# A change to a kernel

A Trainium2 kernel in raw Bass. Each change is traced through the code before it is run; then its result is given, and at the end why.

## The inputs

The reference program's inputs, by name, type and shape:

~~~text
x: float32 [32, 64, 512]
ctx_768: float32 [32, 512, 384]
mask_BxS2_bf1: bool [32, 512]
L0_xattn_Wq: float32 [512, 512]
L0_xattn_Wk: float32 [384, 512]
L0_xattn_Wv: float32 [384, 512]
L0_xattn_Wo: float32 [512, 512]
L0_attn_wq: float32 [512, 512]
L0_attn_wk: float32 [512, 512]
L0_attn_wv: float32 [512, 512]
L0_attn_wo: float32 [512, 512]
L0_ffn_w_router: float32 [512]
L0_ffn_W1: float32 [512, 2048]
L0_ffn_b1: float32 [2048]
L0_ffn_W2: float32 [2048, 512]
L0_ffn_b2: float32 [512]
~~~

## The kernel

This version passes the check below. Parts that the changes do not touch are left out, as marked.

~~~python
from contextlib import ExitStack
import numpy as np
import concourse.bass as bass
from concourse import mybir
F32 = mybir.dt.float32
F32R = mybir.dt.float32r
U8 = mybir.dt.uint8
ALU = mybir.AluOpType
ACT = mybir.ActivationFunctionType
AX_X = mybir.AxisListType.X
P = 128
HEADS = 16
# ... lines 13 to 24 left out
def perceiver_layer(nc, x, ctxT, mask, wq, wk, wv, wo, aq, ak, av, ao, router, w1, b1, w2, b2,
                    cos_tab, sin_tab, causal, same_in, before_in, slot_in, out):
    B, SQ, D = x.shape
    _, C, SK = ctxT.shape
    HD = D // HEADS
    DT, CT, KT = D // P, C // P, SK // P
    G = B * SQ // P
    BPG = P // SQ
    CH = 4
    NCH = G // CH
    PAIRS = HEADS // 2
    SCALE = float(HD) ** -0.5
# ... lines 37 to 39 left out
    with stack:
        def sem(name):
            return stack.enter_context(nc.semaphore(name))
        s_stood = sem("stood")
        def settle(eng):
            eng.sem_inc(s_stood, 1)
        psum = stack.enter_context(nc.psum_tensor("psum", [P, 8, 512], F32))
        bank = [psum[:, i, :] for i in range(8)]
        def at_least(eng, sem, value):
            if not isinstance(value, int) or value > 0:
                eng.wait_ge(sem, value)
        always = Map(nc, nc.sbuf_base)
        tok = always("tok", [P, G, D], F32)
# ... lines 53 to 58 left out
        mv3, rs3 = always("mv3", [P, G, 2], F32), always("rs3", [P, G], F32)
        base = always.at
        m = Map(nc, base)
        wk_h, wk_l = m("wk_h", [P, CT, D], F32R), m("wk_l", [P, CT, D], F32R)
        wv_h, wv_l = m("wv_h", [P, CT, D], F32R), m("wv_l", [P, CT, D], F32R)
        wo_at = m.at
        wo_h, wo_l = m("wo_h", [P, DT, D], F32R), m("wo_l", [P, DT, D], F32R)
        after_xw = m.at
        wq_r = m("wq_r", [P, DT, D], F32)
        wq_h, wq_l = m("wq_h", [P, DT, D], F32R), m("wq_l", [P, DT, D], F32R)
        wk_r, wv_r = m("wk_r", [P, CT, D], F32), m("wv_r", [P, CT, D], F32)
        wo_r = m("wo_r", [P, DT, D], F32)
        xn = m("xn", [P, CH, D], F32)
        xnT_h, xnT_l = m("xnT_h", [P, DT, CH * P], F32R), m("xnT_l", [P, DT, CH * P], F32R)
        end1 = m.at
        s_w = [sem(f"p1_wq{k}") for k in range(DT)]
        s_wkv = [sem(f"p1_w{i}") for i in range(3)]
        s_x0 = [sem(f"p1_x0_{t}") for t in range(CH)]
        s_x = [sem(f"p1_x{i}") for i in range(NCH)]
        s_id = sem("p1_id")
        s_eps = sem("p1_eps")
        s_st, s_var, s_sd, s_rs, s_xn = sem("p1_st"), sem("p1_var"), sem("p1_sd"), sem("p1_rs"), sem("p1_xn")
        s_tr, s_hi, s_lo, s_q, s_qe = sem("p1_tr"), sem("p1_hi"), sem("p1_lo"), sem("p1_q"), sem("p1_qe")
        s_wh, s_wl = sem("p1_wh"), sem("p1_wl")
        s_pw = sem("p1_pw")
# ... lines 84 to 92 stand in the diff
        rsum, rinv = m("rsum", [P, 4], F32), m("rinv", [P, 4], F32)
        assert m.at >= end1, (m.at, end1)
        qz_h, qz_l = m("qz_h", [P, 2, DT, 2, SQ], F32R), m("qz_l", [P, 2, DT, 2, SQ], F32R)
        mask8 = m("mask8", [P, BPG, SK], U8)
        mbias = m("mbias", [P, BPG, SK], F32)
        ctx_at = m.at
        ctx_r = m("ctx_r", [P, CT, SK], F32)
# ... lines 100 to 105 stand in the diff
        s_xr = sem("p2_xres")
        s_z = sem("p2_zero")
        s_cx = sem("p2_cx")
        s_qz = sem("p2_qz")
        s_qd = [sem(f"p2_qd{i}") for i in range(2)]
        s_kk = [sem(f"p2_kk{i}") for i in range(2)]
        s_mb = sem("p2_mb")
# ... lines 113 to 145 stand in the diff
                pe.wait_ge(s_cx, g * (2 * BPG) + 2 * b + 2)
            if not (first and k < 2):
                pe.wait_ge(s_KVl, g * SPT + k - 1)
            for c in range(CT):
                if KV_ORDER[k % TILES][0] == "K":
                    parts = ((wk_h, ctx_h), (wk_l, ctx_h), (wk_h, ctx_l))
                    ops = [(w[:, c, t * P:(t + 1) * P], y[:, b % 2, c, :]) for w, y in parts]
                else:
                    parts = ((ctx_h, wv_h), (ctx_h, wv_l), (ctx_l, wv_h))
                    ops = [(y[:, b % 2, c, t * P:(t + 1) * P], w[:, c, :]) for y, w in parts]
                for i, (stat, mov) in enumerate(ops):
                    ins = pe.matmul(kv_bank(k)[:], stat, mov, start=(c == 0 and i == 0),
                                    stop=(c == CT - 1 and i == PRODUCTS - 1))
            ins.then_inc(s_KV, 1)
        def pe_slot(pe, g, j, first=False, last=False, tail=False):
            s = g * SPT + j
            b, p = j // PAIRS, j % PAIRS
            if not tail:
                if p % 4 == 0:
                    pe.wait_ge(s_qz, g * (BPG * 16) + b * 16 + (p // 4 + 1) * 8)
                    pe.wait_ge(s_qd[p // 4], (g * BPG + b) * 32 + 32)
                if p % 2 == 0:
                    pe.wait_ge(s_kk[p // 2 % 2], moved(g, b * TILES + p) + 64)
                if not (first and j < 2):
                    pe.wait_ge(s_mx, s - 1)
                for q in (qz_h, qz_l):
                    ins = pe.matmul(S_bank[j % 2][:], q[:, p % 2, p // 2, :, :].rearrange("p a b -> p (a b)"),
                                    KK[:, p, :], start=(q is qz_h), stop=(q is qz_l))
# ... lines 174 to 181 stand in the diff
                        ins = pe.matmul(Wo_bank[:], o[:, n, :, :].rearrange("p a b -> p (a b)"), w[:, n, :],
                                        start=(n == 0 and i == 0), stop=(n == DT - 1 and i == PRODUCTS - 1))
                ins.then_inc(s_Wo, 1)
            if not (first and j == 0) and not (tail and j > 0):
                pe.wait_ge(s_pn, s)
                if not (first and j <= 2):
                    pe.wait_ge(s_Tl, s - 2)
                for kt in range(KT):
# ... lines 190 to 243 stand in the diff
            dve.bn_stats(st1[:], tok[:, bass.ds(g - 1, 1), :].rearrange("p a n -> p (a n)")).then_inc(s3_st, 1)
            dve.wait_ge(s3_st, g)
            settle(dve)
            dve.bn_aggr(mv1[:, 0, :], st1[:]).then_inc(s3_ag, 1)
            dve.wait_ge(s3_ag, g)
            dve.tensor_reduce(mv3[:, bass.ds(g - 1, 1), :].rearrange("p a n -> p (a n)"),
                              mv1[:].rearrange("p a n -> p n a"), AX_X, ALU.max).then_inc(s3_mv, 1)
        def layer_norm(dve, t):
            at_least(dve, s3_xn, t)
            dve.tensor_copy(cur[:, 0:2], mv3[:, bass.ds(t, 1), :].rearrange("p a b -> p (a b)"))
            dve.tensor_copy(cur[:, 2:3], rs3[:, bass.ds(t, 1)]).then_inc(s3_cu, 1)
            dve.wait_ge(s3_cu, t + 1)
            dve.tensor_scalar(xn3[:], tok[:, bass.ds(t, 1), :].rearrange("p a n -> p (a n)"), cur[:, 0:1],
                              cur[:, 2:3], ALU.subtract, ALU.mult).then_inc(s3_xn, 1)
        def dve_slot(dve, g, j, first=False, last=False, tail=False):
            s = g * SPT + j
            c = slice(j % 4, j % 4 + 1)
            if not tail:
                dve.wait_ge(s_S, s + 1)
                if not (first and j < 2):
                    dve.wait_ge(s_T, s - 1)
                if j % PAIRS == 0:
                    dve.wait_ge(s_mb, g * BPG + j // PAIRS + 1)
                settle(dve)
                dve.tensor_tensor_reduce(prob[:, j % 2, :], S_bank[j % 2][:], mbias[:, j // PAIRS, :], 1.0,
# ... lines 269 to 296 stand in the diff
            n = g * BPG + b
            if not (first and b == 0):
                sp.wait_ge(s_cx, n * 2)
            settle(sp)
            sp.dma_start(ctx_r[:], ctxT[bass.ds(n, 1), :, :].rearrange("a (t p) n -> p (a t) n", p=P))\
                .then_inc(s_raw, 16)
            if not first:
                sp.wait_ge(s_mb, n - 1)
            settle(sp)
            sp.dma_start(mask8[:, b % BPG, :], mask[bass.ds(n, 1), :].broadcast_to([P, SK])).then_inc(s_mraw[b % BPG], 16)
        def sp_keys(sp, g, k):
            sp.wait_ge(s_KVl, g * SPT + k + 1)
            t = KV_ORDER[k % TILES][1]
            settle(sp)
            for rows, part, place in ((UPPER, k_hi, KK[UPPER, 2 * t, :]), (LOWER, k_hi, KK[LOWER, 2 * t + 1, :]),
                                      (UPPER, k_lo, KK[LOWER, 2 * t, :]), (LOWER, k_lo, KK[UPPER, 2 * t + 1, :])):
                sp.dma_start(place.bitcast(F32), part[rows, t % 2, :].bitcast(F32)).then_inc(s_kk[t % 2], 16)
        def sp_queries(sp, g, b, half):
            sp.wait_ge(s_qz, (g * BPG + b) * 16 + half * 8 + 4)
            t = slice(2 * half, 2 * half + 2)
            settle(sp)
            for pl, rows, other in ((0, UPPER, LOWER), (1, LOWER, UPPER)):
                sp.dma_start(qz_h[other, pl, t, :, :].rearrange("p a b c -> p (a b c)").bitcast(F32),
                             qz_h[rows, pl, t, :, :].rearrange("p a b c -> p (a b c)").bitcast(F32))\
                    .then_inc(s_qd[half], 16)
        def sp_tile(sp, g, first, last):
            if not last:
# ... lines 324 to 330 left out
            if not first:
                sp.wait_ge(s_x1, g + 1)
            settle(sp)
            sp.dma_start(xres[:], xt[:, bass.ds(g, 1), :]).then_inc(s_xr, 16)
            if not last:
# ... lines 336 to 338 left out
            if not last:
# ... lines 340 to 343 left out
        def pool_ctx(pool, g, b, first):
            n = g * BPG + b
            pool.wait_ge(s_raw, n * 16 + 16)
            if not (first and b == 0):
                pool.wait_ge(s_qz, (n - 1) * 16 + 8)
            if not (first and b < 2):
                pool.wait_ge(s_KV, (n - 1) * TILES)
            settle(pool)
            pool.tensor_scalar(ctx_h[:, b % 2, :, :], ctx_r[:], 1.0, None, ALU.mult).then_inc(s_cx, 1)
            pool.wait_ge(s_cx, n * 2 + 1)
            settle(pool)
            pool.tensor_tensor(ctx_l[:, b % 2, :, :], ctx_r[:], ctx_h[:, b % 2, :, :].bitcast(F32),
                               ALU.subtract).then_inc(s_cx, 1)
        def pool_q(pool, g, b, half, first, last):
            n = g * BPG + b
            if not (first and b == 0):
                pool.wait_ge(s_S, n * PAIRS - 4 + 4 * half)
            qt = tok[:, bass.ds(g, 1), :].rearrange("p a (n b q) -> p (a n) b q", n=DT, b=BPG)
            t = slice(2 * half, 2 * half + 2)
            for low in (0, 1):
                for r in range(4):
                    rows = slice(r * HD, (r + 1) * HD)
                    src, dst = qt[rows, t, b, :], qz_h[rows, r // 2, t, r % 2, :]
                    if low or r:
                        pool.wait_ge(s_qz, n * 16 + half * 8 + 4 * low + r)
                    elif half == 0:
                        pool.wait_ge(s_mb, n + 1)
                    elif not last or b < BPG - 1:
                        pool.wait_ge(s_cx, n * 2 + 4)
                    settle(pool)
                    if low:
                        ins = pool.tensor_tensor(qz_l[rows, r // 2, t, r % 2, :], src, dst.bitcast(F32), ALU.subtract)
                    else:
                        ins = pool.tensor_copy(dst, src)
                    ins.then_inc(s_qz, 1)
        def pool_mask(pool, g, b, first):
            n = g * BPG + b
            pool.wait_ge(s_mraw[b], g * 16 + 16)
            if not first:
                pool.wait_ge(s_mx, (n - 1) * PAIRS)
            if not (first and b == 0):
# ... lines 385 to 398 stand in the diff
                tile(g, False, False)
            tile(G - 1, False, True)
        m = Map(nc, base)
        raw3 = m("raw3", [P, 3, DT, D], F32)
        assert m.at <= wo_at
        m = Map(nc, ctx_at)
        qw_h, qw_l = m("aq_h", [P, DT, D], F32R), m("aq_l", [P, DT, D], F32R)
        kw_h = m("ak_h", [P, DT, D], F32R)
        rope = m("rope", [P, 2, HD], F32)
        cmask = m("cmask", [P, SQ], F32)
        assert m.at <= ctx_end
        s3_w = [sem(f"p3_w{i}") for i in range(4)]
# ... lines 411 to 414 left out
        xn_at = PT_end - 4 * (D + 16)
        m = Map(nc, xn_at)
        cur = m("cur", [P, 3], F32)
        xn3 = m("xn3", [P, D], F32)
        xn_end = m.at
        assert m.at <= PT_end
        with nc.Block() as block:
            @block.sync
            def _(sp):
                for t in range(CH):
                    sp.dma_start(tok[:, t, :], xt[:, t, :]).then_inc(s_x0[t], 16)
                for c in range(1, NCH):
                    sp.dma_start(tok[:, c * CH:(c + 1) * CH, :], xt[:, c * CH:(c + 1) * CH, :]).then_inc(s_x[c], 16)
                for i, (r, w) in enumerate(((wk_r, wk), (wv_r, wv), (wo_r, wo))):
# ... lines 429 to 433 left out
            def _(pool):
# ... lines 435 to 441 left out
                def split(i, r, h, l):
# ... lines 443 to 445 left out
                    pool.tensor_tensor(l[:], r[:], h[:].bitcast(F32), ALU.subtract).then_inc(s_pw, 1)
# ... lines 447 to 457 left out
            def _(dve):
                def deviations(c):
                    for t in range(CH):
                        dve.wait_ge(s_x[c] if c else s_x0[t], 16)
                        dve.bn_stats(stats[:, t, :], tok[:, c * CH + t, :]).then_inc(s_st, 1)
# ... lines 463 to 470 left out
                def normalize(c):
                    if c >= 1:
                        dve.wait_ge(s_tr, DT * c)
                    for t in range(CH):
                        dve.tensor_scalar(xn[:, t, :], tok[:, c * CH + t, :], mv[:, t, 0:1], rstd[:, t:t + 1],
                                          ALU.subtract, ALU.mult).then_inc(s_xn, 1)
                def low(c, k):
                    dve.wait_ge(s_hi, DT * c + k + 1)
                    dve.tensor_tensor(xnT_l[:, k, :], bank[k][:], xnT_h[:, k, :].bitcast(F32),
                                      ALU.subtract).then_inc(s_lo, 1)
                deviations(0)
                normalize(0)
                for k in range(DT):
                    dve.wait_ge(s_wh, k + 1)
                    dve.tensor_tensor(wq_l[:, k, :], wq_r[:, k, :], wq_h[:, k, :].bitcast(F32),
                                      ALU.subtract).then_inc(s_wl, 1)
                    low(0, k)
                deviations(1)
                normalize(1)
                for c in range(1, NCH):
                    low(c, 0)
                    low(c, 1)
# ... lines 493 to 495 left out
                    low(c, 2)
                    low(c, 3)
            @block.scalar
            def _(act):
# ... lines 500 to 502 left out
                def deviation(c):
                    act.wait_ge(s_var, CH * (c + 1))
                    act.activation(rstd[:], mv[:, :, 1], ACT.Sqrt, bias=epsb[:]).then_inc(s_sd, 1)
                def high(c, k):
# ... lines 507 to 509 left out
                    act.activation(xnT_h[:, k, :], bank[k][:], ACT.Copy).then_inc(s_hi, 1)
                deviation(0)
                for k in range(DT):
                    act.wait_ge(s_w[k], 16)
                    act.activation(wq_h[:, k, :], wq_r[:, k, :], ACT.Copy).then_inc(s_wh, 1)
# ... lines 515 to 517 left out
                for c in range(NCH):
# ... lines 519 to 524 left out
                    for mt in range(DT):
                        act.activation(
                            tok[:, c * CH:(c + 1) * CH, mt * P:(mt + 1) * P],
                            bank[4 + mt][:].rearrange("p (t n) -> p t n", t=CH), ACT.Copy).then_inc(s_qe, 1)
# ... lines 529 to 533 left out
            def _(pe):
                def transpose(c, k):
# ... lines 536 to 538 left out
                    for t in range(CH):
                        ins = pe.transpose(bank[k][:, t * P:(t + 1) * P], xn[:, t, k * P:(k + 1) * P], ident[:])
# ... lines 541 to 544 left out
                for c in range(NCH):
                    for k in range(DT):
# ... lines 547 to 549 left out
                        for mt in range(DT):
                            if c >= 1 and k == 0:
                                pe.wait_ge(s_qe, DT * (c - 1) + mt + 1)
                            for w, y in ((wq_h, xnT_h), (wq_h, xnT_l), (wq_l, xnT_h)):
                                ins = pe.matmul(bank[4 + mt][:], w[:, k, mt * P:(mt + 1) * P], y[:, k, :],
# ... lines 555 to 564 left out
        with nc.Block() as block:
            @block.sync
            def _(sp):
                for k in range(0, AHEAD, 2):
                    sp_keys(sp, 0, k)
                tiles(sp, lambda g, first, last: sp_tile(sp, g, first, last))
                sp.wait_ge(s_KV, B * TILES)
                for i, w in enumerate((aq, ak, av)):
                    sp.dma_start(raw3[:, i], w.rearrange("(t p) n -> p t n", p=P)).then_inc(s3_w[i], 16)
                for i in range(BPG):
                    rows = slice(i * SQ, (i + 1) * SQ)
                    sp.dma_start(rope[rows, 0, :], cos_tab).then_inc(s3_c, 16)
                    sp.dma_start(rope[rows, 1, :], sin_tab).then_inc(s3_c, 16)
                    sp.dma_start(cmask[rows, :], causal).then_inc(s3_c, 16)
# ... lines 579 to 584 stand in the diff
                pool.tensor_scalar(qw_h[:], raw3[:, 0], 1.0, None, ALU.mult).then_inc(s3_ws, 1)
                pool.wait_ge(s3_ws, 1)
                pool.tensor_tensor(qw_l[:], raw3[:, 0], qw_h[:].bitcast(F32), ALU.subtract).then_inc(s3_ws, 1)
                pool.wait_ge(s3_w[1], 16)
                pool.wait_ge(s3_ws, 2)
                pool.tensor_scalar(kw_h[:], raw3[:, 1], 1.0, None, ALU.mult).then_inc(s3_ws, 1)
            @block.tensor
            def _(pe):
                def tile(g, first, last):
                    for j in range(SPT):
                        pe_slot(pe, g, j, first, last)
# ... lines 596 to 602 stand in the diff
                def tile(g, first, last):
                    for j in range(SPT):
                        act_slot(act, g, j, first, last)
# ... lines 606 to 612 stand in the diff
            @block.vector
            def _(dve):
                def tile(g, first, last):
                    for j in range(SPT):
                        dve_slot(dve, g, j, first, last)
                dve.sem_inc(s_x1, 1)
# ... lines 619 to 630 stand in the diff
        FF = w1.shape[0]
        ST = B * KEEP // P
        m = Map(nc, ctx_end)
        b1_sb, b2_sb = m("b1_sb", [P, FF], F32), m("b2_sb", [P, D], F32)
        router_sb = m("router_sb", [P, D], F32)
        ones = m("ones", [P, P], F32)
        same, before = m("same", [P, P], F32), m("before", [P, P], F32)
        slot_no = m("slot_no", [P, 2, P], F32)
        assert m.at <= nc.sbuf_usable_end, m.at
        s4_c, s4_on = sem("p4_const"), sem("p4_ones")
        nmr = m("nmr", [P, G], F32)
# ... lines 642 to 644 left out
        kw_l = m("ak_l", [P, DT, D], F32R)
        vw_h, vw_l = m("av_h", [P, DT, D], F32R), m("av_l", [P, DT, D], F32R)
        ow_r = m("ao_r", [P, DT, D], F32)
        ow_h, ow_l = m("ao_h", [P, DT, D], F32R), m("ao_l", [P, DT, D], F32R)
        qb = m("qb", [P, DT, BPG, 4, SQ], F32)
        pb_h = m("pb_h", [P, DT, BPG, 2, P], F32R)
        sm = m("sm", [P, 2, DT, 2, BPG, SQ], F32)
# ... lines 652 to 655 left out
        v_h = m("v_h", [P, 2, D], F32R)
        r_cos, r_sin = m("r_cos", [P, D], F32), m("r_sin", [P, D], F32)
        q_r, k_r = m("q_r", [P, D], F32), m("k_r", [P, D], F32)
        mx3, rc3 = m("mx3", [P, HEADS], F32), m("rc3", [P, 2, HEADS], F32)
        o_h, o_l = m("o_h", [P, DT, BPG, SQ], F32R), m("o_l", [P, DT, BPG, SQ], F32R)
        assert m.at <= ctx_at, (m.at, ctx_at)
        m = Map(nc, base)
        pb_l, v_l = m("pb_l", [P, DT, BPG, 2, P], F32R), m("v_l", [P, 2, D], F32R)
# ... lines 664 to 675 left out
        def has(t):
            return not isinstance(t, int) or 0 <= t < G
        def one_tile(t):
            return tok[:, bass.ds(t, 1), :].rearrange("p a n -> p (a n)")
        def project(pe, b, y_h, y_l, w_h, w_l):
            for k in range(DT):
                for i, (y, w) in enumerate(((y_h, w_h), (y_h, w_l), (y_l, w_h))):
                    ins = pe.matmul(b, y[:, k, :], w[:, k, :], start=(k == 0 and i == 0),
                                    stop=(k == DT - 1 and i == PRODUCTS - 1))
            return ins
        def pe3(pe, t, par):
            nxt = 1 - par
            if has(t):
                pe.wait_ge(s3_aq, t + 1)
                at_least(pe, s3_xl, t + 2 if not isinstance(t, int) else min(t + 2, G))
                for n in range(DT):
                    ins = pe.transpose(bank[0][:, n * P:(n + 1) * P], q_r[:, n * P:(n + 1) * P], ident[:])
                ins.then_inc(s3_Tq, 1)
                pe.wait_ge(s3_ak, t + 1)
                for n in range(DT):
                    ins = pe.transpose(bank[1][:, n * P:(n + 1) * P], k_r[:, n * P:(n + 1) * P], ident[:])
                ins.then_inc(s3_Tk, 1)
            if has(t + 1):
                at_least(pe, s3_xl, t + 2)
                at_least(pe, s3_v, t + 1)
                if isinstance(t, int) and t == -1:
                    pe.wait_ge(s3_ws, 2)
                project(pe, bank[2], x3_h[:, nxt, :, :], x3_l[:, nxt, :, :], qw_h, qw_l).then_inc(s3_Q, 1)
            if has(t):
                pe.wait_ge(s3_kT, t + 1)
                pe.wait_ge(s3_qa, 4 * t + 4)
                for n in range(DT):
# ... lines 708 to 711 left out
                    for b in range(BPG):
                        for pl in range(2):
                            at = pl * 2 * P + b * SQ
                            ins = pe.matmul(bank[4 + n % 2][:, at:at + P],
# ... lines 716 to 718 left out
            if has(t + 1):
                at_least(pe, s3_x, t - 1)
                if isinstance(t, int) and t == -1:
                    pe.wait_ge(s3_ws, 3)
                    pe.wait_ge(s3_wd, 1)
                project(pe, bank[3], x3_h[:, nxt, :, :], x3_l[:, nxt, :, :], kw_h, kw_l).then_inc(s3_K, 1)
            if has(t - 1):
                pe.wait_ge(s3_pn, t)
                for h in range(2):
                    for i in range(4):
                        n, pl = 2 * h + i // 2, i % 2
                        ins = pe.transpose(bank[h][:, i * P:(i + 1) * P],
                                           sm[:, nxt, n, pl, :, :].rearrange("p b k -> p (b k)"), ident[:])
                    ins.then_inc(s3_PT, 1)
            if has(t + 1):
                pe.wait_ge(s3_rq, 2 * t + 4)
                if isinstance(t, int) and t == -1:
                    pe.wait_ge(s3_wa, 1)
                    pe.wait_ge(s3_wd, 2)
                project(pe, bank[2], x3_h[:, nxt, :, :], x3_l[:, nxt, :, :], vw_h, vw_l).then_inc(s3_V, 1)
            if has(t - 1):
                pe.wait_ge(s3_v, t)
                for n in range(DT):
# ... lines 742 to 747 left out
                    for i, (v, p) in enumerate(((v_h, pb_h), (v_l, pb_h), (v_h, pb_l))):
                        ins = pe.matmul(bank[(6, 7, 4, 5)[n]], v[:, nxt, n * P:(n + 1) * P],
# ... lines 750 to 782 left out
        def p_block(h, b):
            rows, heads = slice(b * SQ, (b + 1) * SQ), slice(2 * h, 2 * h + 2)
            return (bank[h][rows, :].rearrange("p (n l c) -> p n l c", n=2, l=2),
                    pb_h[rows, heads, b, :, :], pb_l[rows, heads, b, :, :])
        def act3(act, t, par):
            nxt = 1 - par
            copy = lambda o, i: act.activation(o, i, ACT.Copy)
            if has(t):
# ... lines 791 to 795 left out
                copy(k_T[:].rearrange("p n c -> p (n c)"), bank[1]).then_inc(s3_kT, 1)
# ... lines 797 to 803 left out
            if has(t):
                act.wait_ge(s3_su, t + 1)
                s_ = sm[:, par].rearrange("p a b c d -> p (a b c d)")
                act.activation(s_, s_, ACT.Exp).then_inc(s3_ex, 1)
# ... lines 808 to 814 left out
            if has(t + 2):
                act.wait_ge(s3_XT, t + 3)
                at_least(act, s3_V, t + 1)
                copy(x3_h[:, par].rearrange("p n c -> p (n c)"), bank[0]).then_inc(s3_xh, 1)
            if has(t + 1):
# ... lines 820 to 824 left out
                copy(v_h[:, nxt, :], bank[2]).then_inc(s3_vh, 1)
        def rotate_parts(dve, psum_bank, done, pool_sem, pool_count):
            at_least(dve, pool_sem, pool_count)
            p4 = psum_bank.rearrange("p (h i) -> p h i", h=HEADS)
            dve.tensor_tensor(r_cos[:].rearrange("p (h i) -> p h i", h=HEADS), p4,
                              rope[:, 0:1, :].broadcast_to([P, HEADS, HD]), ALU.mult).then_inc(done, 1)
# ... lines 831 to 836 left out
        def next_stats(dve, t):
# ... lines 838 to 844 left out
            dve.tensor_copy(mv3[:, bass.ds(t, 1), :], mv1[:]).then_inc(s4_mv, 1)
        def act_deviations(act, tiles):
            act.wait_ge(s4_mv, tiles.stop)
            act.activation(rs3[:, tiles], mv3[:, tiles, 1], ACT.Sqrt, bias=epsb[:]).then_inc(s4_sd, 1)
# ... lines 849 to 855 left out
        def dve3(dve, t, par):
# ... lines 857 to 862 left out
            if has(t):
                at_least(dve, s3_PT, 2 * t - 2)
                for n in range(DT):
                    dve.wait_ge(s3_S, 4 * t + n + 1)
                    src = bank[4 + n % 2].rearrange("p (u w) -> p u w", w=P)[:, :, 0:SQ]
                    dve.scalar_tensor_tensor(out=sm[:, par, n].rearrange("p l b k -> p (l b) k"), in0=src,
                                             scalar=SCALE, in1=cmask[:].rearrange("p (a k) -> p a k", a=1)
                                             .broadcast_to([P, 4, SQ]), op0=ALU.mult, op1=ALU.add).then_inc(s3_ms, 1)
# ... lines 871 to 881 left out
            if has(t - 1):
                at_least(dve, s3_PV, 2 * t - 2)
                for h in range(2):
                    for b in range(BPG):
                        src, high, low = p_block(h, b)
                        dve.wait_ge(s3_pa, 4 * (t - 1) + 2 * h + b + 1)
                        dve.tensor_tensor(low, src, high.bitcast(F32), ALU.subtract).then_inc(s3_pd, 1)
            if has(t - 1):
                at_least(dve, s3_Wo, t - 1)
                for pair in range(2):
                    for r in range(4):
                        src, high, low = o_block(pair, r)
                        dve.wait_ge(s3_oa, 8 * (t - 1) + 4 * pair + r + 1)
                        dve.tensor_tensor(low, src, high.bitcast(F32), ALU.subtract).then_inc(s3_od, 1)
            if has(t + 2):
                dve.wait_ge(s3_xh, t + 3)
                dve.tensor_tensor(x3_l[:, par].rearrange("p n c -> p (n c)"), bank[0],
                                  x3_h[:, par].rearrange("p n c -> p (n c)").bitcast(F32),
                                  ALU.subtract).then_inc(s3_xl, 1)
            if has(t + 1):
                dve.wait_ge(s3_vh, t + 2)
                dve.tensor_tensor(v_l[:, nxt, :], bank[2], v_h[:, nxt, :].bitcast(F32), ALU.subtract).then_inc(s3_v, 1)
            if has(t):
                dve.wait_ge(s3_ex, t + 1)
                dve.tensor_reduce(rc3[:, 0, :], sm[:, par].rearrange("p n l b k -> p (n l b) k"), AX_X,
                                  ALU.add).then_inc(s3_sm, 1)
# ... lines 908 to 910 left out
            if isinstance(t, int) and t == 0:
                dve.wait_ge(s3_z, 3)
                dve.wait_ge(s3_wa, 2)
                dve.tensor_tensor(ow_l[:], ow_r[:], ow_h[:].bitcast(F32), ALU.subtract).then_inc(s3_wd, 1)
            if isinstance(t, int) and t == G:
                dve_deviations(dve, MOST, 0)
            if has(t - 1):
                dve.wait_ge(s3_Wo, t)
                dve.tensor_tensor(one_tile(t - 1), bank[3], one_tile(t - 1), ALU.add).then_inc(s3_x, 1)
        def pool3(pool, t, par):
            if has(t + 1):
# ... lines 922 to 924 left out
                pool.tensor_tensor(q_r[:], r_cos[:], r_sin[:], ALU.add).then_inc(s3_aq, 1)
            if has(t):
# ... lines 927 to 929 left out
                pool.tensor_tensor(s_, s_, mx3[:].rearrange("p (u a) -> p u a", a=1).broadcast_to([P, HEADS, SQ]),
                                   ALU.subtract).then_inc(s3_su, 1)
            if has(t + 1):
# ... lines 933 to 935 left out
                pool.tensor_tensor(k_r[:], r_cos[:], r_sin[:], ALU.add).then_inc(s3_ak, 1)
            if has(t):
# ... lines 938 to 940 left out
                pool.tensor_tensor(s_, s_, rc3[:, 1, :].rearrange("p (u a) -> p u a", a=1)
                                   .broadcast_to([P, HEADS, SQ]), ALU.mult).then_inc(s3_pn, 1)
# ... lines 943 to 950 left out
        with nc.Block() as block:
            @block.sync
            def _(sp):
# ... lines 954 to 960 left out
                sp.dma_start(b2_sb[:], b2.rearrange("(a n) -> a n", a=1).broadcast_to([P, D])).then_inc(s4_c, 16)
# ... lines 962 to 970 left out
            def _(dve):
                def low(weights, h, l):
                    dve.tensor_tensor(l[:], raw3[:, weights], h[:].bitcast(F32), ALU.subtract).then_inc(s3_wd, 1)
# ... lines 974 to 976 left out
                dve.reciprocal(rs3[:, G - 1:G], rs3[:, G - 1:G]).then_inc(s3_rs, 1)
# ... lines 978 to 982 left out
                dve.wait_ge(s3_c, 16 * 3 * BPG)
                steps(dve, dve3, -1)
            @block.scalar
            def _(act):
                act3(act, -2, 0)
                act.wait_ge(s3_w[2], 16)
                act.activation(vw_h[:], raw3[:, 2], ACT.Copy).then_inc(s3_wa, 1)
                act.wait_ge(s3_mv, G)
                act.activation(rs3[:, G - 1:G], mv3[:, G - 1, 1:2], ACT.Sqrt, bias=epsb[:]).then_inc(s3_sd, 1)
# ... lines 992 to 1027 left out
        def load(sp, f, n, e):
            at_least(sp, s5_wl, n - DEEP + 1)
            settle(sp)
            sp.dma_start(w_r[:, e, 0, :], w1[bass.ds(f, 1), :, :].rearrange("a p n -> p (a n)")).then_inc(s5_w[e], 16)
            sp.dma_start(w_r[:, e, 1, :], w2[bass.ds(f, 1), :, :].rearrange("a p n -> p (a n)")).then_inc(s5_w[e], 16)
        def split_high(act, n, e):
            act.wait_ge(s5_w[e], 32 * (n // DEEP + 1) if isinstance(n, int) else (n - e) * (32 // DEEP) + 32)
            at_least(act, s5_Y, n - DEEP + 1)
            act.activation(w_h[:, e], w_r[:, e], ACT.Copy).then_inc(s5_wh, 1)
        def split_low(pool, n, e):
            pool.wait_ge(s5_wh, n + 1)
            settle(pool)
            pool.tensor_tensor(w_l[:, e], w_r[:, e], w_h[:, e].bitcast(F32), ALU.subtract).then_inc(s5_wl, 1)
# ... lines 1041 to 1053 left out
        with nc.Block() as block:
            @block.sync
            def _(sp):
                for f in range(DEEP):
                    load(sp, f, f, f)
                def store(q):
                    if q == 0:
                        return
                    for t in range(G):
                        sp.wait_ge(s5_x, t + 1)
                        sp.dma_start(outt[:, t, :], tok[:, t, :]).then_inc(s5_out, 16)
                    sp.wait_ge(s5_out, 16 * G)
                ffn_tiles(sp, lambda f, n, e, q: None if isinstance(n, int) and n < DEEP else load(sp, f, n, e), store)
            @block.gpsimd
            def _(pool):
                def add(c):
                    pool.wait_ge(s4_xn, CH * c + CH)
                    t = tok[:, c * CH:(c + 1) * CH, :]
                    pool.tensor_tensor(t, t, xn4[:, c % XN], ALU.add).then_inc(s4_tk, 1)
# ... lines 1073 to 1078 left out
            def _(dve):
                def scores(c):
                    for t in range(CH):
                        dve.wait_ge(s4_xn, CH * c + t + 1)
                        n = CH * c + t
                        dve.tensor_tensor_reduce(dots[:, t, :], xn4[:, c % XN, t, :], router_sb[:], 1.0, 0.0,
                                                 ALU.mult, ALU.add, s_all[:, n:n + 1]).then_inc(s4_s, 1)
# ... lines 1086 to 1091 left out
                def compare(c):
                    dve.wait_ge(s4_R, c + 1)
                    for t in range(CH):
                        row, own = bank4(c, 0)[:, t * P:(t + 1) * P], s_all[:, c * CH + t:c * CH + t + 1]
                        dve.scalar_tensor_tensor(out=junk[:, 2 * t, :], in0=row, scalar=own, in1=same[:],
                                                 op0=ALU.is_gt, op1=ALU.mult, accum_out=r1[:, t:t + 1]).then_inc(s4_eq, 1)
                        dve.scalar_tensor_tensor(out=junk[:, 2 * t + 1, :], in0=row, scalar=own, in1=before[:],
                                                 op0=ALU.is_equal, op1=ALU.mult, accum_out=r2[:, t:t + 1]).then_inc(s4_eq, 1)
                def one_hot(c):
                    dve.wait_ge(s4_eq, 2 * CH * (c + 1))
                    dve.tensor_tensor(rank[:], r1[:], r2[:], ALU.add).then_inc(s4_rk, 1)
# ... lines 1103 to 1108 left out
                def low(c, h):
                    dve.wait_ge(s4_gh, 2 * c + h + 1)
                    at = slice((2 * c + h) * P, (2 * c + h + 1) * P)
                    dve.tensor_tensor(xs_l[:, :, at], bank4(c, 1 + h).rearrange("p (k n) -> p k n", k=DT),
                                      xs_h[:, :, at].bitcast(F32), ALU.subtract).then_inc(s4_gl, 1)
# ... lines 1114 to 1131 left out
                def split(f, n, e, q):
# ... lines 1133 to 1137 left out
                    dve.tensor_tensor(hid_l[:, e, :], hid[:, e, :], hid_h[:, e, :].bitcast(F32),
                                      ALU.subtract).then_inc(s5_gl, 1)
                    if isinstance(n, int) and n in between:
                        between[n]()
                def update(q):
                    dve.wait_ge(s5_Y, FF * (q + 1))
                    at_least(dve, s5_Sc, TPC * q)
                    for i in range(4):
                        dve.tensor_tensor(y_sb[:, i, :], y_bank[i], b2_sb[:], ALU.add).then_inc(s5_y, 1)
# ... lines 1147 to 1149 left out
                    for t in range(TPC * q, TPC * (q + 1)):
                        dve.wait_ge(s5_Sc, t + 1)
                        dve.scalar_tensor_tensor(out=tok[:, t, :], in0=sc_bank[t % 2], scalar=w_all[:, t:t + 1],
                                                 in1=tok[:, t, :], op0=ALU.mult, op1=ALU.add).then_inc(s5_x, 1)
                ffn_tiles(dve, split, update)
            @block.scalar
            def _(act):
                def normalize(c):
# ... lines 1158 to 1161 left out
                    for t in range(CH):
                        n = CH * c + t
                        act.activation(xn4[:, c % XN, t, :], tok[:, n, :], ACT.Identity, bias=nmr[:, n:n + 1],
                                       scale=rs3[:, n:n + 1]).then_inc(s4_xn, 1)
                def high(c, h):
                    act.wait_ge(s4_G, 2 * c + h + 1)
                    at = slice((2 * c + h) * P, (2 * c + h + 1) * P)
                    act.activation(xs_h[:, :, at], bank4(c, 1 + h).rearrange("p (k n) -> p k n", k=DT),
                                   ACT.Copy).then_inc(s4_gh, 1)
                def one_hots(c):
                    act.wait_ge(s4_T, c + 1)
                    act.activation(ohT[:, c * CH:(c + 1) * CH, :], bank4(c, 3).rearrange("p (k n) -> p k n", k=CH),
                                   ACT.Copy).then_inc(s4_oc, 1)
# ... lines 1175 to 1187 left out
                def weights():
                    act.wait_ge(s4_s, G)
# ... lines 1190 to 1192 left out
                def gelu(f, n, e, q):
# ... lines 1194 to 1197 left out
                    act.activation(hid[:, e % 2, :], h_bank[e % 2], ACT.Gelu_apprx_tanh,
                                   bias=b1_sb[:, bass.ds(f, 1)]).then_inc(s5_g, 1)
# ... lines 1200 to 1203 left out
            def _(pe):
# ... lines 1205 to 1238 left out
                def hidden(n, e, q):
                    pe.wait_ge(s5_wl, n + 1)
                    at_least(pe, s5_g, n - 1)
                    for k in range(DT):
                        cols = slice(q * 4 * P, (q + 1) * 4 * P)
# ... lines 1244 to 1282 left out
def constants(queries, hd, theta=10000.0):
# ... lines 1284 to 1324 left out
~~~

## The check

Each version is built for the chip and then run in the instruction-level simulator with its race detector on. The run must end, and the outputs must be finite and agree with the reference within bounds. A version can fail by a data race, a semaphore race, a deadlock, NaN or inf, wrong values, a read of memory that it has not written, or a refusal by the build. The simulator fills memory that was never written with NaN and refuses most reads of bytes that still belong to an earlier tile.

## Change 1, to the kernel above

~~~diff
--- before.py
+++ after.py
@@ -84,9 +84,9 @@
         m = Map(nc, after_xw)
         xres = m("xres", [P, 1, D], F32)
         KK = m("KK", [P, PAIRS, SK], F32R)
-        V_h, V_l = m("V_h", [P, 2, KT, D], F32R), m("V_l", [P, 2, KT, D], F32R)
+        V_hl = m("V_hl", [P, 2, KT, PAIRS, 2, 2 * HD], F32R)
         prob = m("prob", [P, 2, SK], F32)
-        PT_h, PT_l = m("PT_h", [P, 2, KT, 2, P], F32R), m("PT_l", [P, 2, KT, 2, P], F32R)
+        PT = m("PT", [P, 4, KT, 2, P], F32R)
         PT_end = m.at
         OT_h, OT_l = m("OT_h", [P, DT, BPG, SQ], F32R), m("OT_l", [P, DT, BPG, SQ], F32R)
         mx, nmx = m("mx", [P, 4], F32), m("nmx", [P, 4], F32)
@@ -100,6 +100,7 @@
         ctx_h, ctx_l = m("ctx_h", [P, 2, CT, SK], F32R), m("ctx_l", [P, 2, CT, SK], F32R)
         ctx_end = m.at
         k_hi, k_lo = m("k_hi", [P, 2, SK], F32R), m("k_lo", [P, 2, SK], F32R)
+        o_main, o_sum = m("o_main", [P // 2, 2, P], F32), m("o_sum", [P, 2, 2, SQ], F32)
         assert m.at <= nc.sbuf_usable_end, m.at
         s_raw = sem("p2_ctx")
         s_mraw = [sem(f"p2_mask{i}") for i in range(BPG)]
@@ -113,33 +114,35 @@
         s_S, s_KV, s_T, s_PV, s_Wo = sem("p2_S"), sem("p2_KV"), sem("p2_T"), sem("p2_PV"), sem("p2_Wo")
         s_mx, s_nm, s_ex, s_ri, s_pn = sem("p2_mx"), sem("p2_nm"), sem("p2_ex"), sem("p2_ri"), sem("p2_pn")
         s_Th, s_Tl, s_KVh, s_KVl = sem("p2_Th"), sem("p2_Tl"), sem("p2_KVh"), sem("p2_KVl")
-        s_Oh, s_Ol = sem("p2_Oh"), sem("p2_Ol")
+        s_Oa, s_Of, s_Oh, s_Ol = sem("p2_Oa"), sem("p2_Of"), sem("p2_Oh"), sem("p2_Ol")
         s_x1 = sem("p2_x1")
-        S_bank, KV_bank, T_bank, PV_bank, Wo_bank = bank[0:2], bank[2:4], bank[4:6], bank[6], bank[7]
+        S_bank, KV_bank, T_bank, PV_bank, Wo_bank = bank[0:2], bank[2:4], bank[4:6], bank[6:8], bank[6]
         SPT = BPG * PAIRS
         AHEAD = 6
         TILES = KT + DT
         KV_ORDER = [(kind, t) for t in range(DT) for kind in "KV"]
-        GROUPS = BPG * DT
         UPPER, LOWER = slice(0, P // 2), slice(P // 2, P)
         PRODUCTS = 3
-        def group(j, lag):
-            n = (j - lag) // 2
-            return n, n % DT, (n % GROUPS) // DT
+        QUADS = SPT // 2
+        def quad(m):
+            return m % DT, m % QUADS // DT
         def kv_bank(k):
             return KV_bank[k % 2]
         def high_part(k):
             kind, t = KV_ORDER[k % TILES]
-            return V_h[:, (k // TILES) % 2, t, :] if kind == "V" else k_hi[:, t % 2, :]
+            return V_hl[:, (k // TILES) % 2, t, :, 0, :] if kind == "V" else k_hi[:, t % 2, :]
         def low_part(k):
             kind, t = KV_ORDER[k % TILES]
-            return V_l[:, (k // TILES) % 2, t, :] if kind == "V" else k_lo[:, t % 2, :]
+            return V_hl[:, (k // TILES) % 2, t, :, 1, :] if kind == "V" else k_lo[:, t % 2, :]
+        def kv_source(k):
+            b = kv_bank(k)
+            return b.rearrange("p (a n) -> p a n", a=PAIRS) if KV_ORDER[k % TILES][0] == "V" else b
         def moved(g, k):
             return (g * BPG + k // TILES) * (64 * DT // 2) + k % TILES // 4 * 64
         def pt_half(j, low):
-            return (PT_l if low else PT_h)[:, (j // 2) % 2, :, j % 2, :]
-        def heads_of(psum, r):
-            return psum[r * HD:(r + 1) * HD, :].rearrange("p (n h q) -> p n h q", n=2, h=4)[:, :, r, :]
+            return PT[:, j % 4, :, 1 if low else 0, :]
+        def pv_part(m, rows):
+            return PV_bank[m % 2][rows, :].rearrange("p (a l n) -> p a l n", a=2, l=2)
         def pe_kv(pe, g, k, first):
             b, t = k // TILES, KV_ORDER[k % TILES][1]
             if k % TILES == 0:
@@ -174,8 +177,9 @@
                 ins.then_inc(s_S, 1)
                 if not (last and j + AHEAD >= SPT):
                     pe_kv(pe, g, j + AHEAD, first)
-            if j == 3 and not first:
-                pe.wait_ge(s_Ol, g * (2 * GROUPS))
+            if j == 6 and not first:
+                pe.wait_ge(s_Ol, g * DT)
+                pe.wait_ge(s_Of, g * (4 * QUADS) + (0 if tail else 4))
                 pe.wait_ge(s_x1, g)
                 for n in range(DT):
                     for i, (o, w) in enumerate(((OT_h, wo_h), (OT_l, wo_h), (OT_h, wo_l))):
@@ -190,54 +194,56 @@
                     ins = pe.transpose(T_bank[(j - 1) % 2][:, kt * P:(kt + 1) * P],
                                        prob[:, (j - 1) % 2, kt * P:(kt + 1) * P], ident[:])
                 ins.then_inc(s_T, 1)
-            if j % 2 == 1 and not (first and j == 1) and not (tail and j > 1):
-                n, quarter, odd = group(j, 3)
-                pe.wait_ge(s_Tl, s - 1)
-                if j % PAIRS == 3:
-                    pe.wait_ge(s_KVl, g * SPT + (j // PAIRS + 1) * TILES)
-                if n % 2 == 0 and not (first and n == 0):
-                    pe.wait_ge(s_Ol, g * (2 * GROUPS) + 2 * n)
-                half = n % 2 * 2 * P
+            if not (first and j < 3) and not (tail and j > 2):
+                x = j - 3
+                m = x // 2
+                pe.wait_ge(s_Tl, s - 2)
+                if x % PAIRS == 0:
+                    pe.wait_ge(s_KVl, g * SPT + x + TILES)
+                if x % 2 == 0 and not (first and m < 2):
+                    pe.wait_ge(s_Of, g * (4 * QUADS) + 4 * (m - 1))
+                if x == 4 and not first:
+                    pe.wait_ge(s_x1, g + 1)
+                half = slice(x % 2 * 2 * P, (x % 2 + 1) * 2 * P)
                 for kt in range(KT):
-                    for i, (v, t) in enumerate(((V_h, PT_h), (V_h, PT_l), (V_l, PT_h))):
-                        ins = pe.matmul(PV_bank[:, half:half + 2 * P], v[:, odd, kt, quarter * P:(quarter + 1) * P],
-                                        t[:, n % 2, kt, :, :].rearrange("p a b -> p (a b)"),
-                                        start=(kt == 0 and i == 0), stop=(kt == KT - 1 and i == PRODUCTS - 1))
+                    ins = pe.matmul(PV_bank[m % 2][:, half],
+                                    V_hl[:, x % SPT // PAIRS, kt, x % PAIRS, :, :].rearrange("p a b -> p (a b)"),
+                                    PT[:, x % 4, kt, :, :].rearrange("p a b -> p (a b)"),
+                                    start=(kt == 0), stop=(kt == KT - 1))
                 ins.then_inc(s_PV, 1)
         def act_kv(act, g, k):
             act.wait_ge(s_KV, g * SPT + k + 1)
             if KV_ORDER[k % TILES][0] == "K" and not (isinstance(g, int) and g == 0 and k < 4):
                 act.wait_ge(s_kk[k // 2 % 2], moved(g, k))
-            act.activation(high_part(k), kv_bank(k), ACT.Copy).then_inc(s_KVh, 1)
+            act.activation(high_part(k), kv_source(k), ACT.Copy).then_inc(s_KVh, 1)
         def dve_kv(dve, g, k):
             dve.wait_ge(s_KVh, g * SPT + k + 1)
-            dve.tensor_tensor(low_part(k), kv_bank(k), high_part(k).bitcast(F32), ALU.subtract).then_inc(s_KVl, 1)
+            dve.tensor_tensor(low_part(k), kv_source(k), high_part(k).bitcast(F32), ALU.subtract).then_inc(s_KVl, 1)
         def act_slot(act, g, j, first=False, last=False, tail=False):
             s = g * SPT + j
+            c = slice(j % 4, j % 4 + 1)
             if not (first and j < 2) and not (tail and j > 1):
                 act.wait_ge(s_T, s - 1)
                 if not (first and j < 6):
-                    act.wait_ge(s_PV, g * GROUPS + (j - 2) // 2 - 1)
+                    act.wait_ge(s_PV, s - 5)
                 act.activation(pt_half(j - 2, False), T_bank[j % 2].rearrange("p (k n) -> p k n", k=KT),
                                ACT.Copy).then_inc(s_Th, 1)
+            if not tail:
+                act.wait_ge(s_nm, s + 1)
+                act.activation(prob[:, j % 2, :], prob[:, j % 2, :], ACT.Exp, bias=nmx[:, c], scale=SCALE,
+                               accum_out=rsum[:, c]).then_inc(s_ex, 1)
             if not tail and not (last and j - 1 + AHEAD >= SPT) and not (first and j == 0):
                 act_kv(act, g, j - 1 + AHEAD)
-            if j % 4 == 2 and not (first and j == 2):
-                n, quarter, odd = group(j, 4)
-                act.wait_ge(s_PV, g * GROUPS + n + 1)
-                if n == 1 and not first:
+            if j % 4 == 0 and not (first and j < 8):
+                m = (j - 6) // 2
+                n, odd = quad(m)
+                act.wait_ge(s_Of, g * (4 * QUADS) + 4 * m + 4)
+                if m == 1 and not first:
                     act.wait_ge(s_Wo, g)
-                for r in range(4):
-                    act.activation(OT_h[r * HD:(r + 1) * HD, quarter - 1:quarter + 1, odd, :], heads_of(PV_bank, r),
-                                   ACT.Copy).then_inc(s_Oh, 1)
-            if tail:
-                return
-            c = slice(j % 4, j % 4 + 1)
-            act.wait_ge(s_nm, s + 1)
-            act.activation(prob[:, j % 2, :], prob[:, j % 2, :], ACT.Exp, bias=nmx[:, c], scale=SCALE,
-                           accum_out=rsum[:, c]).then_inc(s_ex, 1)
-            act.wait_ge(s_ri, s + 1)
-            act.activation(prob[:, j % 2, :], prob[:, j % 2, :], ACT.Copy, scale=rinv[:, c]).then_inc(s_pn, 1)
+                act.activation(OT_h[:, n - 1:n + 1, odd, :], o_sum[:, m // 2 % 2, :, :], ACT.Copy).then_inc(s_Oh, 1)
+            if not tail:
+                act.wait_ge(s_ri, s + 1)
+                act.activation(prob[:, j % 2, :], prob[:, j % 2, :], ACT.Copy, scale=rinv[:, c]).then_inc(s_pn, 1)
         def dve_stats(dve, g):
             dve.wait_ge(s_x1, g + 1)
             settle(dve)
@@ -269,28 +275,39 @@
                                          -3.0e38, ALU.add, ALU.max, mx[:, c]).then_inc(s_mx, 1)
                 dve.wait_ge(s_mx, s + 1)
                 dve.tensor_scalar(nmx[:, c], mx[:, c], -SCALE, None, ALU.mult).then_inc(s_nm, 1)
+            if j == 7 and not first:
+                dve.wait_ge(s_Wo, g)
+                dve.wait_ge(s_xr, g * 16)
+                dve.tensor_tensor(tok[:, bass.ds(g - 1, 1), :], Wo_bank[:].rearrange("p (a n) -> p a n", a=1),
+                                  xres[:], ALU.add).then_inc(s_x1, 1)
+            m = (j - 5) // 2
+            outputs = j % 2 == 1 and not (first and j < 5) and not (tail and j > 3)
+            quads = g * QUADS + m
+            if outputs:
+                dve.wait_ge(s_PV, g * SPT + 2 * m + 2)
+                dve.tensor_reduce(o_main[:], pv_part(m, UPPER).rearrange("p a l n -> p a n l"), AX_X,
+                                  ALU.add).then_inc(s_Oa, 1)
             if not (first and j < 2) and not (tail and j > 1):
                 dve.wait_ge(s_Th, s - 1)
                 dve.tensor_tensor(pt_half(j - 2, True), T_bank[j % 2].rearrange("p (k n) -> p k n", k=KT),
                                   pt_half(j - 2, False).bitcast(F32), ALU.subtract).then_inc(s_Tl, 1)
-            if not tail and not (last and j - 1 + AHEAD >= SPT) and not (first and j == 0):
-                dve_kv(dve, g, j - 1 + AHEAD)
-            if j % 4 == 2 and not (first and j == 2):
-                n, quarter, odd = group(j, 4)
-                dve.wait_ge(s_Oh, g * (2 * GROUPS) + 2 * n + 2)
-                for r in range(4):
-                    rows, two = slice(r * HD, (r + 1) * HD), slice(quarter - 1, quarter + 1)
-                    dve.tensor_tensor(OT_l[rows, two, odd, :], heads_of(PV_bank, r),
-                                      OT_h[rows, two, odd, :].bitcast(F32), ALU.subtract).then_inc(s_Ol, 1)
-            if j == 5 and not first:
-                dve.wait_ge(s_Wo, g)
-                dve.wait_ge(s_xr, g * 16)
-                dve.tensor_tensor(tok[:, bass.ds(g - 1, 1), :], Wo_bank[:].rearrange("p (a n) -> p a n", a=1),
-                                  xres[:], ALU.add).then_inc(s_x1, 1)
+            if outputs:
+                dve.wait_ge(s_Oa, quads + 1)
+                if m % 2 == 0 and not (first and m < 4):
+                    dve.wait_ge(s_Ol, (g * QUADS + m) // 2 - 1 if isinstance(g, int) else g * DT + (m // 2 - 1))
+                for a in range(2):
+                    for h in range(2):
+                        rows, cols = slice(h * HD, (h + 1) * HD), slice(h * SQ, (h + 1) * SQ)
+                        low = slice(P // 2 + h * HD, P // 2 + (h + 1) * HD)
+                        place = slice(a * 2 * HD + h * HD, a * 2 * HD + (h + 1) * HD)
+                        dve.tensor_tensor(o_sum[place, m // 2 % 2, m % 2, :], pv_part(m, low)[:, a, 0, cols],
+                                          o_main[rows, a, cols], ALU.add).then_inc(s_Of, 1)
             if tail:
                 return
             dve.wait_ge(s_ex, s + 1)
             dve.reciprocal(rinv[:, c], rsum[:, c]).then_inc(s_ri, 1)
+            if not (last and j - 1 + AHEAD >= SPT) and not (first and j == 0):
+                dve_kv(dve, g, j - 1 + AHEAD)
             if j == 11 and not first:
                 dve_stats(dve, g)
         def sp_context(sp, g, b, first):
@@ -385,14 +402,26 @@
                 pool.wait_ge(s_qz, n * 16)
             settle(pool)
             pool.tensor_scalar(mbias[:, b, :], mask8[:, b, :], -1.0, BIG, ALU.add, ALU.mult).then_inc(s_mb, 1)
+        def pool_outputs(pool, g, i, queries):
+            n, odd = quad(2 * i + 1)
+            pool.wait_ge(s_Oh, g * DT + i + 1)
+            pool.wait_ge(s_qz, queries)
+            settle(pool)
+            pool.tensor_tensor(OT_l[:, n - 1:n + 1, odd, :], o_sum[:, i % 2, :, :],
+                               OT_h[:, n - 1:n + 1, odd, :].bitcast(F32), ALU.subtract).then_inc(s_Ol, 1)
+            pool.wait_ge(s_Ol, g * DT + i + 1)
         def pool_tile(pool, g, first=False, last=False):
             for b in range(BPG):
                 if not (first and b == 0):
                     pool_mask(pool, g, b, first)
                     pool_q(pool, g, b, 0, first, last)
+                if not first:
+                    pool_outputs(pool, g, b * 2 - 3, (g * BPG + b) * 16 + 8)
                 if not (last and b == BPG - 1):
                     pool_ctx(pool, g, b + 1, first)
                 pool_q(pool, g, b, 1, first, last)
+                if not (first and b == 0):
+                    pool_outputs(pool, g, b * 2 - 2, (g * BPG + b) * 16 + 16)
         def tiles(eng, tile):
             tile(0, True, False)
             with eng.Fori(1, G - 1) as g:
@@ -579,6 +608,8 @@
             @block.gpsimd
             def _(pool):
                 tiles(pool, lambda g, first, last: pool_tile(pool, g, first, last))
+                for i in range(-3, 0):
+                    pool_outputs(pool, G, i, B * 16)
                 pool.wait_ge(s_KV, B * TILES)
                 pool.wait_ge(s_qz, B * 16)
                 pool.wait_ge(s3_w[0], 16)
@@ -596,7 +627,7 @@
                 for k in range(2, AHEAD):
                     pe_kv(pe, 0, k, True)
                 tiles(pe, tile)
-                for j in range(4):
+                for j in (0, 1, 2, 6):
                     pe_slot(pe, G, j, tail=True)
             @block.scalar
             def _(act):
@@ -606,7 +637,7 @@
                 for k in range(AHEAD):
                     act_kv(act, 0, k)
                 tiles(act, tile)
-                for j in range(4):
+                for j in (0, 1, 4):
                     act_slot(act, G, j, tail=True)
                 act.wait_ge(s3_mv, G - 1)
                 act.activation(rs3[:, 0:G - 1], mv3[:, 0:G - 1, 1], ACT.Sqrt, bias=epsb[:]).then_inc(s3_sd, 1)
@@ -619,12 +650,12 @@
                 for k in range(AHEAD):
                     dve_kv(dve, 0, k)
                 tiles(dve, tile)
-                for j in range(6):
-                    if j == 5:
+                for j in (0, 1, 2, 3, 7):
+                    if j == 7:
                         dve.wait_ge(s3_sd, 1)
                         dve.reciprocal(rs3[:, 0:G - 1], rs3[:, 0:G - 1]).then_inc(s3_rs, 1)
                         dve.wait_ge(s3_rs, 1)
-                        dve.wait_ge(s_PV, G * GROUPS)
+                        dve.wait_ge(s_PV, G * SPT)
                         layer_norm(dve, 0)
                     dve_slot(dve, G, j, tail=True)
         KEEP = SQ // 2
~~~

### Trace

1. Hunks in order.
- `V_hl` replaces `V_h`/`V_l`. `PT` (4 slots) replaces `PT_h`/`PT_l`. `o_main` and `o_sum` are added after `k_lo`. Semaphores `s_Oa` and `s_Of` are added.
- `PV_bank` becomes banks 6 and 7, and `Wo_bank` becomes bank 6. The helpers `quad`, `kv_source` and `pv_part` arrive.
- PE: Wo moves to j=6. One PV group runs per slot, with 128 stationary and 256 moving columns.
- ACT: Exp moves before `act_kv`, and OT_h is copied from `o_sum` at j%4==0.
- DVE: x1 moves to j=7, a reduce and four adds form the outputs, and `dve_kv` moves last.
- Pool writes OT_l through `pool_outputs`. The tails change to match.

2. Shapes. The score stationary has 2*SQ columns for 128 output rows, so SQ=64, BPG=2, HD=32, D=512, KT=4, PAIRS=8, SPT=16, QUADS=8.
`V_hl` is 2*4*8*2*64 = 8192 words, against 4096+4096 before. `PT` is 4*4*2*128 = 4096 words, against 2048+2048. `PT_end` and the `end1` assertion therefore do not move.
`o_main` and `o_sum` add 1024 B each. The sizes behind `base` are partly left out, so the total cannot be formed; growth is 2 KiB.

3. Arithmetic. Rows 0-63 of the output hold Vhi times (PThi | PTlo), and rows 64-127 hold Vlo times the same.
The reduce over l gives Vhi*(PThi+PTlo). The add takes `pv_part(m, low)[:, a, 0, cols]`, which is Vlo*PThi. These are the same three products as before.
Slot p holds heads 2p and 2p+1, since `qz_h[rows, r // 2, t, r % 2]` places them so, and V columns 64p..64p+63 match. `place` = 64a+32h is head 2a+h inside its quarter, which is what OT needs.

4. Do negative indices land right? At j=0, x=-3: m=-2, bank 6, half 1, V slot 13//8=1, pair 5, PT slot 1. All equal those of x=13, whose partner x=12 ran at j=15 into bank 6, half 0.

5. Operand rules. The adds read PSUM rows 64+32h and SBUF rows 32h and write rows 64a+32h.
In the Trainium skill (VectorE, two instructions with no wait) the compiler's refusal compares the start partitions of SBUF inputs. Here only one input is SBUF, so the mismatch is outside it.
Pool touches only SBUF (`o_sum`, OT). `o_main` has 64 partitions; the body of `Map` is left out, so nothing is concluded from it.

6. Is PT overwritten early? ACT at slot j writes PT slot (j-2)%4, last read by x=j-6. Its wait `s_PV, s - 5` is exactly that group's count. DVE's low half follows `s_Th`.

7. Is V overwritten early? Key/value tile k=17 writes V slot 0, last read by x=7 at PE slot 10. At ACT slot 12 the wait `s_PV, s - 5` covers only x=6, which looks one short.
But `act_kv` also waits `s_KV` for tile 17, a matmul issued at PE slot 11. Per the Trainium skill's TensorE page, MATMULs start and complete in program order, so x=7 is done. Slot 1 is the same: k=9 at PE slot 3 against x=15 at slot 2.
Before the PV reads, `s_KVl, g*SPT + x + TILES` asks 8 at x=0 and 16 at x=8, which covers all V tiles of that batch.

8. PV banks. Quad m writes bank m%2, last used by quad m-2. The wait 4*(m-1) means quads up to m-2 have finished all four adds.
DVE reads only after `s_PV` reaches 2m+2, both halves. The second half's start clears written-bits over the bank but not data, and the first half is already complete.

9. Wo in bank 6. Quad 0 (slots 3, 4) must be read first: PE j=6 waits `s_Of` >= 32g+4, reached in DVE slot 5. Quad 2 (x=4, slot 7) waits `s_x1` >= g+1, raised after DVE reads Wo.
DVE slot 7 needs S of slot 7, which PE issues before that PV, so there is no cycle. Slot 6's PV goes to bank 7.

10. `o_main` has one buffer. Write to read is closed by `s_Oa, quads + 1`. Next reduce against the previous adds: no semaphore orders them by the time of the reduce, only the DVE queue, which the skill calls strict FIFO.
Is such a write-after-read accepted? `dve_stats` has `bn_aggr` rewrite `mv1` after the prior trip's `tensor_reduce` read it, with no wait on `s3_mv`, in a version that the detector passes.

11. `o_sum` has slots by m//2%2. At j=5 (m=0) the wait is 4g-1, so pair index 4g-2, the slot's previous user, is finished by Pool, and Pool itself waited for ACT's copy. At j=1 the wait is 4g-2, at j=9 it is 4g. In the first tile m=4 waits 1, pair 0.

12. Pool order. Tile 0 does only i=0, so Ol=1. Tile 1 does -3, -2, -1, 0, reaching 2, 3, 4, 5. The tail does -3, -2, -1, reaching 4G.
Can PE j=6 wait for ever on Ol=4g? That needs i=-1, after `pool_q(g,1,0)`, which asks S >= 16g+4 (slot 3), and mask (g,1).
The mask DMA follows the context DMA inside the same SP function, and PE slot 2 needs that context. ACT's matching copy at slot 4 needs DVE slot 3. There is no loop.
The `queries` values 32g+8, 32g+16, 32g+24, 32g+32 match 16 increments per batch.

13. Does SP jam, since it waits `s_x1, g + 1`, now raised at slot 7 instead of 5? The old slot 5 already ran `dve_kv(10)` before x1, and `act_kv(10)` needs K6 moved, so SP had to issue K6 before that wait. K8 is first needed by `act_kv(12)` in ACT slot 7 and by PE slot 8, both behind DVE's x1 without blocking it. The surrounding SP lines are left out.

14. ACT/DVE reorder. Exp(j) needs S(j). DVE's reciprocal needs Exp(j) and precedes `dve_kv`. ACT runs `act_kv` before waiting `s_ri`. PE's kv(j+6) needs low part j+4, from DVE slot j-1. This has no cycle.

15. OT and tails. ACT m=1 waits `s_Wo, g` before rewriting OT_h. Later pairs and Pool follow from that.
Tail: PE x=-3..-1 at j=0, 1, 2 brings s_PV to 16G, DVE j=1, 3 finish Of=32G, ACT j=0, 4 finish Oh=4G, Pool gives Ol=4G, PE j=6 does Wo, DVE j=7 takes it. `cur`/`xn3` lie in the last 2112 bytes of PT slot 3 and are written after `s_PV` >= G*SPT.

16. Weighing: no fault followed to a failure. The riskiest new access is V_hl's rewrite two slots after its last read, closed by `act.wait_ge(s_KV, g * SPT + k + 1)`; next is `o_main` on queue order. What remains open is the unseen `Map`, the SBUF total and the SP order. The forecast is a pass.

Verdict before the run: it passes the check (chance of passing: 79 in 100).

### Result

The version failed with a data race.

~~~text
RaceCondition: Single-core race (core 0)
WRITE(o_main_94) without proper synchronization with prior op READ(o_main_94) which is DVE instruction #2300, but this WRITE is only synchronized with DVE instructions through #2299.
Prior Instruction I-4505 : DVE TensorTensor wait:S[p2_Ol]>=62 out=[dt.float32@o_sum_95_set+128:[[256, 32], [1, 64]]] in=[dt.float32@psum_set+265216:[[4096, 32], [1, 64]], dt.float32@o_main_94_set:[[256, 32], [1, 64]]] op=AluOpType.add  update:S[p2_Of]++1
Current Instruction I-4510 : DVE TensorReduce wait:S[p2_PV]>=256 out=[dt.float32@o_main_94_set:[[256, 64], [1, 256]]] in=[dt.float32@psum_set+3584:[[4096, 64], [256, 2], [1, 128], [128, 2]]] op=AluOpType.add axis=AxisListType.X  update:S[p2_Oa]++1
~~~

## Trying a fix

The message's WRITE is the `tensor_reduce` into `o_main` of tail slot j=3: G=16 and m=-1 give `s_PV` 16*16-2+2 = 256. The READ is the first add of tail slot j=1: m=-2 gives `s_Ol` (128-2)//2-1 = 62. That add is DVE #2300; the write is synchronized only through #2299. Step 10 relied on queue order. In a full slot, `dve.wait_ge(s_mx, s + 1)` waits for a later DVE instruction and so covers the previous adds. The new tail takes slots 1, 2 and 3 without that wait, and `s_PV` does not depend on those adds. The change's single `o_main` needs completion of its previous readers. Waiting on `s_Of` directly before the reduce gives this in every slot, including the first tile; `o_main` has no other writer.

~~~diff
--- before.py
+++ after.py
@@ -285,4 +285,5 @@
             quads = g * QUADS + m
             if outputs:
+                at_least(dve, s_Of, g * (4 * QUADS) + 4 * m)
                 dve.wait_ge(s_PV, g * SPT + 2 * m + 2)
                 dve.tensor_reduce(o_main[:], pv_part(m, UPPER).rearrange("p a l n -> p a n l"), AX_X,
~~~

At tail j=3 the new wait asks 16*32-4 = 508, exactly the adds through m=-2, all earlier in DVE's order, so it cannot deadlock. The first tile's m=0 gives 0 and `at_least` omits it; loop counts stay positive. No space is added. The remaining risks are a later fault hidden in the tail or next block, and the extra loop-valued waits. Ordinary slots already passed the detector up to this point, which favours a pass. Chance of passing: 88 in 100.

The patched version passed the check.

The run confirms that this wait closes the race and that no second fault was hidden in the tail; the patched version was not run on a chip. It cures the fault: `s_Of` orders the last read of `o_main` before the rewrite. In ordinary slots it adds nothing that `s_mx` had not already ordered. No part of the change is given up, and a wait in the tail alone was not tested.

## Why change 1 failed

The message shows that queue order does not count here; a DVE write counts as ordered after a DVE read only if a semaphore wait or an explicit drain covers that read. Before the change there was no `o_main`: ACT and DVE read the PSUM output bank directly through `heads_of`.

By the Trainium skill's VectorE model, the reduce is held: it reads PSUM from quadrant 0, while the last add read PSUM from quadrant 3. It then starts after earlier Vector instructions finish, so by that model only the checker objects. No vendor document describes that model, and the case was not run on a chip.

The trace in hindsight. Step 10 found the exact pair and closed it wrongly: "only the DVE queue, which the skill calls strict FIFO", then `mv1` as precedent. FIFO says nothing about what the detector accepts.

The precedent does not match. Before `bn_aggr` rewrites `mv1`, DVE executes `dve.wait_ge(s3_st, g)` on a `bn_stats` issued after the earlier `tensor_reduce`, so a later DVE completion is already waited for.

Asking which wait plays that part for `o_main` gives `s_mx` in ordinary slots, so step 10's "no semaphore orders them by the time of the reduce" was too broad there. In the tail list `(0, 1, 2, 3, 7)` it gives none for the reduce at j=3: `if not tail:` removes it, and PE's last group waits on DVE only as far as the `s_Tl` subtract issued just before the adds.

Step 15 ran this tail for counts but did not carry the `o_main` question into it. Those counts hold, and the patched version passes with them unchanged.

To carry over. When one scratch buffer is read and then rewritten on the same DVE queue, find for every trip, tail calls included, a semaphore wait or an explicit drain that covers the last read. Before citing a precedent, check that it has no such wait of its own.
